# A change to a kernel

A Trainium2 kernel in raw Bass. Each change is traced through the code before it is run; then its result is given, and at the end why.

## The inputs

From the reference program:

~~~python
kernel_name = 'mk_sandwich_d1_jaxref_r8_dc7ed8'
~~~

The reference program's inputs, by name, type and shape:

~~~text
L0_attn_x: float32 [16, 256, 128]
L0_attn_Wq: float32 [8, 128, 16]
L0_attn_bq: float32 [8, 16]
L0_attn_Wk: float32 [8, 128, 16]
L0_attn_bk: float32 [8, 16]
L0_attn_Wv: float32 [8, 128, 16]
L0_attn_bv: float32 [8, 16]
L0_attn_Wc2q: float32 [8, 16, 8]
L0_attn_bc2q: float32 [8, 8]
L0_attn_Wo: float32 [128, 128]
L0_attn_bo: float32 [128]
L0_attn_g1: float32 [128]
L0_attn_beta1: float32 [128]
L0_attn_g2: float32 [128]
L0_attn_beta2: float32 [128]
L0_attn_W1: float32 [128, 512]
L0_attn_b1: float32 [512]
L0_attn_Wm: float32 [512, 8]
L0_attn_bm: float32 [8]
L0_attn_Wqo: float32 [8, 512]
L0_attn_bqo: float32 [512]
L0_attn_W2: float32 [512, 128]
L0_attn_b2: float32 [128]
L0_ffn_gate_w: float32 [128, 8]
L0_ffn_w1: float32 [8, 128, 512]
L0_ffn_b1: float32 [8, 512]
L0_ffn_w2: float32 [8, 512, 128]
L0_ffn_b2: float32 [8, 128]
~~~

## The kernel

This version passes the check below. Parts that the changes do not touch are left out, as marked.

~~~python
from contextlib import ExitStack
import concourse.bass as bass
from concourse import mybir
F32 = mybir.dt.float32
BF16 = mybir.dt.bfloat16
FP16 = mybir.dt.float16
I32 = mybir.dt.int32
ALU = mybir.AluOpType
ACT = mybir.ActivationFunctionType
AX_X = mybir.AxisListType.X
AX_XY = mybir.AxisListType.XY
P = 128
# ... lines 13 to 24 left out
):
    NB, S, C = x_d.shape
    H, _, HD = Wq.shape
    NQ = Wc2q.shape[2]
    FF = W1.shape[1]
    NE, _, EF = ew1.shape
    assert C == P and H * HD == P and S == 2 * P and FF == 4 * P and EF == 4 * P
    TPB = S // P
    NT = NB * TPB
    GT = 4
    NG = NT // GT
    NH = 2
    GH = NG // NH
    TH = NT // NH
    NX = NE + 2
    ZW = C + NX
    FC = FF // P
    EC = EF // P
    HP = H // 2
# ... lines 44 to 56 left out
    with ctx:
        def sb(name, shape, dt=F32):
            return ctx.enter_context(nc.sbuf_tensor(name, shape, dt))
        def sem(name):
            return ctx.enter_context(nc.semaphore(name))
        ps = ctx.enter_context(nc.psum_tensor("ps", [P, 8, 512], F32))
        slot = [ps[:, 2 * i:2 * i + 2, :].rearrange("p a n -> p (a n)") for i in range(3)]
        tbank = ps[:, 6, :]
        hbank = ps[:, 7, :]
# ... lines 66 to 100 left out
        w1_sb, w1T, w2_sb, b1c_bc = setup(FF), setup(FC, P), setup(FC, C), setup(FC, P)
        wqo9 = setup(FF)[0:NQ + 1, :]
        wqoT, wBT, CE = setup(FC, P), setup(P), setup(ZW)
        be1_cols, be2_cols, E0 = setup(P), setup(P), setup(NX)
# ... lines 105 to 120 left out
        n2 = sb("n2", [P, NT, 2 * H])
        inv = sb("inv", [P, NT, 2 * H])
# ... lines 123 to 130 left out
        hT = sb("hT", [P, 512])
# ... lines 132 to 141 left out
        wo_sb = sb("wo_sb", [P, C])
        vec_bc = sb("vec_bc", [P, 5, C])
        bo_bc, g1_bc, be1_bc, g2_bc, be2_bc = (vec_bc[:, i, :] for i in range(5))
        wm_sb = sb("wm_sb", [P, FC, NQ])
        b1c = sb("b1c", [P, FC])
        bm_row = sb("bm_row", [1, NQ])
        b2_row = sb("b2_row", [1, C])
        xs_d = nc.dram_tensor("sorted_rows", [NBLK * TS, ROW], F32).ap()
        e9 = sb("e9", [1, P])
        one = sb("one", [1, P])
        wA = sb("wA", [P, NQ])
        bA_bc = sb("bA_bc", [P, NQ])
        cols = sb("cols", [P, 4])
        vecs = sb("vecs", [P, NX])
        vecs_c = sb("vecs_c", [P, NX])
        wo_c = sb("wo_c", [P, C])
        be2c_bc = sb("be2c_bc", [P, C])
        M1 = sb("M1", [P, ZW])
        MB = sb("MB", [P, GT, ZW])
        bg_bc = sb("bg_bc", [P, NE + 1])
        mean_w = sb("mean_w", [P, 2])
        wA_at = sb("wA_at", [P, GH, 32])
# ... lines 164 to 171 left out
        halfpi = sb("halfpi", [P, 1])
        gb = sb("gb", [P, 5, GT, P])
# ... lines 174 to 208 left out
        small = sb("small", [P, 8])
# ... lines 210 to 253 left out
        inv_h = sem("inv_h")
        nrm_half = sem("nrm_half")
        stood = sem("stood")
# ... lines 257 to 262 stand in the diff
        post_loaded = sem("post_loaded")
        set_pe = sem("set_pe")
        set_cp = sem("set_cp")
# ... lines 266 to 292 left out
        fs = {n: sem("f_" + n) for n in (
            "bias xr xT_ps xT h_ps g y_ps yT y_tr wy st var r veps idx idxa nrm res").split()}
# ... lines 295 to 301 left out
        g_norm = gb[:, 2, 0, 0:TPB * 2 * H].rearrange("p (t h) -> p t h", t=TPB)
        g_row = gb[0:H, 3, :, :].rearrange("p t n -> p (t n)")
        g_qrow = gb[0:H, 4, :, :].rearrange("p t n -> p (t n)")
        g_cos = gb[:, 0:2, :, :].rearrange("p a t n -> p (a t n)")
# ... lines 306 to 337 left out
        PARTS = [slice(0, 2 * GT), slice(2 * GT, NT)]
# ... lines 339 to 364 left out
        def _(sp):
# ... lines 366 to 371 left out
            for h in range(H):
                sp.dma_start(bdiag[HD * h:HD * h + HD, NQ * h:NQ * h + NQ], Wc2q[h]).then_inc(bd_loaded, 16)
            sp.dma_start(w1_sb[:, :], W1).then_inc(post_loaded, 16)
            sp.dma_start(wm_sb[:, :, :], Wm.rearrange("(c p) n -> p c n", p=P)).then_inc(post_loaded, 16)
            sp.dma_start(b1c[:, :], b1.rearrange("(c p) -> p c", p=P), allow_slow_non_contiguous=True).then_inc(post_loaded, 16)
            sp.dma_start(bm_row[:, :], bm.rearrange("(a n) -> a n", a=1)).then_inc(post_loaded, 16)
            sp.dma_start(wqo9[0:NQ, :], Wqo).then_inc(post_loaded, 16)
            sp.dma_start(wqo9[NQ:NQ + 1, :], bqo.rearrange("(a n) -> a n", a=1)).then_inc(post_loaded, 16)
            sp.dma_start(w2_sb[:, :, :], W2.rearrange("(c p) n -> p c n", p=P)).then_inc(post_loaded, 16)
            sp.dma_start(b2_row[:, :], b2.rearrange("(a n) -> a n", a=1)).then_inc(post_loaded, 16)
            sp.dma_start(wo_sb[:, :], Wo).then_inc(post_loaded, 16)
            for i, v in enumerate((bo, g1, beta1, g2, beta2)):
                sp.dma_start(vec_bc[:, i, :], v.partition_broadcast(P)).then_inc(post_loaded, 16)
            sp.dma_start(gw_sb[:, :], gate_w).then_inc(post_loaded, 16)
            for v, o in ((beta2, vecs[:, NE:NE + 1]), (bo, vecs[:, NE + 1:NE + 2]), (g1, cols[:, 0:1]), (g2, cols[:, 1:2]),
                         (beta1, cols[:, 2:3])):
                sp.dma_start(o, v.rearrange("(c a) -> c a", a=1)).then_inc(post_loaded, 16)
            sp.dma_start(eb1_sb[:, :, :], eb1.rearrange("e (c p) -> p e c", p=P), allow_slow_non_contiguous=True).then_inc(post_loaded, 16)
            sp.dma_start(eb2_sb[:, :], eb2.rearrange("e p -> p e"), allow_slow_non_contiguous=True).then_inc(post_loaded, 16)
# ... lines 391 to 402 left out
            def get_qk(b):
                i = b % 3
                sp.wait_ge(qk_put[b % 2], 16 * (b // 2 + 1))
                if b >= 3:
                    sp.wait_ge(unit_ready, unit_no["log", b - 3, HP - 1] + 1)
# ... lines 408 to 411 left out
                for lo, n, first_k in ((0, 48, 0), (48, 32, 16), (80, 16, 32)):
                    sp.dma_start(cqT[i][lo:lo + n, :, :], q[0:n]).then_inc(qk_in[i], 16)
                    sp.dma_start(ckT[i][lo:lo + n, :, :], k[first_k:first_k + n]).then_inc(qk_in[i], 16)
            def get_u(b):
                i = b % 2
                sp.wait_ge(u_put[i], 32 * (b // 2 + 1))
                if b >= 2:
                    sp.wait_ge(unit_ready, unit_no["cos", b - 2, HP - 1] + 1)
                q, k = (u_d[i][s].rearrange("j (n h) s -> (j n) h s", h=H) for s in range(2))
                for lo in (0, 16):
                    sp.dma_start(uqT[i][lo:lo + 16, :, :], q).then_inc(u_in[i], 16)
# ... lines 423 to 435 left out
            def zeros(n):
                lo = z_at[0]
                z_at[0] += n
                sp.dma_start(zv[:, lo:lo + n, :], zrow[:, :].unsqueeze(1).to_broadcast([P, n, ROW])).then_inc(z_stored, 16)
# ... lines 440 to 501 left out
        def _(pool):
# ... lines 503 to 511 left out
            nc.gpsimd.memset(one[:, :], 1.0).then_inc(consts_ready, 1)
            nc.gpsimd.memset(vb[:, :, 0:H * VW].rearrange("p t (h n) -> p t h n", h=H)[:, :, :, HD:VW], 1.0).then_inc(consts_ready, 1)
            nc.gpsimd.memset(vb[:, :, H * VW:H * VW + 16], 1.0).then_inc(consts_ready, 1)
            nc.gpsimd.memset(halfpi[:, :], PI / 2).then_inc(consts_ready, 1)
            nc.gpsimd.memset(e9[:, :], 0.0).then_inc(consts_ready, 1)
            nc.gpsimd.memset(wqoT[:, :, :], 0.0).then_inc(consts_ready, 1)
            nc.gpsimd.memset(mean_at[:, :, :], 0.0).then_inc(consts_ready, 1)
            nc.gpsimd.memset(wA_at[:, :, :], 0.0).then_inc(consts_ready, 1)
            nc.gpsimd.memset(gw_at[:, :, :], 0.0).then_inc(consts_ready, 1)
            nc.gpsimd.memset(MB[:, :, :], 0.0).then_inc(consts_ready, 1)
# ... lines 522 to 524 left out
            nc.gpsimd.memset(e9.rearrange("p (r n) -> p r n", n=32)[:, :, NQ:NQ + 1], 1.0).then_inc(consts_ready, 1)
# ... lines 526 to 537 left out
            own_steps = [0]
            def chain(ins):
                own_steps[0] += 1
                ins.then_inc(pool_own, 1)
                pool.wait_ge(pool_own, own_steps[0])
            def split_qk(b):
# ... lines 544 to 553 left out
                chain(nc.gpsimd.tensor_tensor(qk_rest[:, :, :], x[:, :, :], to[:, 0:6:5, :], ALU.subtract))
                chain(nc.gpsimd.tensor_copy(to[:, 1:5:3, :], qk_rest[:, :, :]))
                nc.gpsimd.tensor_tensor(to[:, 2:4, :], qk_rest[:, :, :], to[:, 1:5:3, :], ALU.subtract).then_inc(qk_split, 1)
            def split_u(b):
                par = b % 2
                pool.wait_ge(inv_h, 1 if b < 2 * GT // TPB else 2)
# ... lines 560 to 564 left out
                by = inv[:, b * TPB:(b + 1) * TPB, :].rearrange("p t (a h) -> p (t a) h", a=2).unsqueeze(2).to_broadcast([P, 2 * TPB, NQ, H])
                chain(nc.gpsimd.tensor_tensor(u_tok.rearrange("p t (a n h) -> p (t a) n h", a=2, n=NQ), u, by, ALU.mult))
                chain(nc.gpsimd.tensor_copy(u_two[par][:, 0, :, :], u_tok[:, :, :]))
                nc.gpsimd.tensor_tensor(u_two[par][:, 1, :, :], u_tok[:, :, :], u_two[par][:, 0, :, :], ALU.subtract).then_inc(u_split, 1)
# ... lines 569 to 580 left out
            pool.wait_ge(post_loaded, 16 * 22)
            for g in range(GH):
                nc.gpsimd.tensor_copy(gw_at[:, g, 16 * g:16 * g + NE + 1], vecs[:, 0:NE + 1]).then_inc(consts_ready, 1)
            split_u(0)
            split_u(1)
            nc.gpsimd.tensor_copy(b1c_bc[:, :, :], b1c[:, :].unsqueeze(2).to_broadcast([P, FC, P])).then_inc(consts_ready, 1)
            nc.gpsimd.tensor_copy(be1_cols[:, :], cols[:, 2:3].to_broadcast([P, P])).then_inc(consts_ready, 1)
            nc.gpsimd.tensor_scalar(CE[:, 0:C], ident[:, :], -1.0 / C, None, ALU.add).then_inc(consts_ready, 1)
            def split_max(b, r):
                pool.wait_ge(unit_free, unit_no["max", b, 2 * r + 1] + 1)
                if b:
                    pool.wait_ge(turn_ps, turn_no[f"m{r}", b - 1] + 1)
                m = mxs[:, b % 2, :, 4 * r:4 * r + 4]
# ... lines 594 to 599 stand in the diff
                    split_u(b + 2)
                    split_qk(b + 2)
                if not last:
# ... lines 603 to 608 stand in the diff
            for h in range(NH):
                nc.gpsimd.memset(qe9[h][:, :, :], 0.0).then_inc(step["zero"], 1)
            nc.gpsimd.tensor_copy(srow[:, :, C + 1], tok_id[:, :]).then_inc(step["ids"], 1)
# ... lines 612 to 621 left out
            nc.gpsimd.tensor_tensor(tri_m[:, :], tri[:, :], ones[:, :], ALU.subtract).then_inc(step["ids"], 1)
# ... lines 623 to 628 left out
            def std_y(h):
# ... lines 630 to 632 left out
                nc.gpsimd.tensor_tensor(qe9[h][:, :, NQ], T(0, h), T(1, h), ALU.mult).then_inc(step["sa"], 1)
# ... lines 634 to 646 left out
            def scatter(h, lo, hi):
                pool.wait_ge(rsem["i"], h + 1)
                pool.wait_ge(step["xr"], h + 1)
                for t in range(h * TH + lo, h * TH + hi):
# ... lines 651 to 689 left out
        def _(act):
# ... lines 691 to 698 left out
            nc.scalar.copy(wT[:, :, :].rearrange("p a n -> p (a n)"), ps[:, 4, 0:2 * P]).then_inc(set_cp, 1)
            def turn_x(g):
                act.wait_ge(xnT_ps, g + 1)
                nc.scalar.copy(xnT[:, g * GT * P:(g + 1) * GT * P], ps[:, 6 + g % 2, :]).then_inc(xnT_ready, 1)
# ... lines 703 to 712 left out
            def take_qk(b, bank):
# ... lines 714 to 718 left out
                for i in range(2):
                    q = nc.scalar.activation(qk32[b % 2][:, i, :], bank[:, i * S:(i + 1) * S], ACT.Identity, bias=qk_col[:, i:i + 1])
                q.then_inc(turn_out if b >= 2 else qk_out, 1)
            def take_u(b):
# ... lines 723 to 725 left out
                nc.scalar.copy(u_turned[b % 2].rearrange("p j s -> p (j s)"), th[:, 0:2 * S]).then_inc(turn_out, 1)
            def take_max(b, r):
# ... lines 728 to 730 left out
                nc.scalar.copy(mrow[:, r, :], tb[0:H, 0:S]).then_inc(turn_out, 1)
            def roots(hh):
                act.wait_ge(nrm, hh + 1)
                nc.scalar.activation(inv[:, PARTS[hh], :], n2[:, PARTS[hh], :], ACT.Sqrt).then_inc(nrm_half, 1)
# ... lines 735 to 749 left out
            nc.scalar.copy(usq[0], ps[:, 5, :]).then_inc(step["xg"], 1)
            nc.scalar.activation(hT[:, 0:1], halfpi[:, 0:1], ACT.Sin)
            def body(b, par, first, last, slow):
                def sin(n):
                    if slow:
                        act.wait_ge(g_f, b * HP + n + 1)
                        src = g_cos
                    else:
                        act.wait_ge(unit_ready, unit_no["cos", b, n] + 1)
                        src = slot_of("cos", b, n)
# ... lines 760 to 766 stand in the diff
                    nc.scalar.activation(W[par1][:, n, :], W[par1][:, n, :], ACT.Exp).then_inc(p_ready, 1)
                def heads_out(b1):
# ... lines 769 to 774 stand in the diff
                if first and not slow:
                    take_max(0, 0)
                sin(1)
# ... lines 778 to 789 stand in the diff
                        heads_out(b - 1)
                    if n == 1 and not last:
                        take_max(b + 1, 0)
                if last:
                    exp(b, par, HP - 1)
# ... lines 795 to 797 left out
            def turn(g):
# ... lines 799 to 801 left out
                nc.scalar.copy(aT[g % 2], ps[:, 0, :]).then_inc(step["aT"], 1)
            def take_acc(h):
# ... lines 804 to 806 left out
                nc.scalar.copy(acc_s, ps[0:64, 2 + h, :]).then_inc(step["acc"], 1)
# ... lines 808 to 815 left out
            def cos(h):
                act.wait_ge(step["ang"], h + 1)
                nc.scalar.activation(qm[:, h, 3, :, :], qm[:, h, 1, :, :], ACT.Sin, bias=halfpi[:, 0:1], scale=-2 * PI).then_inc(step["cos"], 1)
            def turn_qe(g):
# ... lines 820 to 822 left out
                nc.scalar.copy(qeT[g % 2], ps[:, g % 2, 0:P]).then_inc(step["qeT"], 1)
# ... lines 824 to 919 left out
            def f_xT(i, j):
                act.wait_ge(fs["xT_ps"], DEPTH * i + j + 1)
                nc.scalar.copy(fxT[j % 2], ps[:, 0, 0:TS]).then_inc(fs["xT"], 1)
            def f_body(i, j):
                s = DEPTH * i + j
                par = j % 2
                for c in range(EC):
                    if c % 2 == 0:
                        act.wait_ge(fs["h_ps"], s * (EC // 2) + c // 2 + 1)
                    bias = fbias[:, s, c:c + 1] if isinstance(s, int) else fbias[:, bass.ds(s, 1), c:c + 1].rearrange("p s c -> p (s c)")
                    nc.scalar.activation(fg[par][:, c, :], ps[:, 1 + 2 * par + c // 2, (c % 2) * TS:(c % 2 + 1) * TS], ACT.Gelu,
                                         bias=bias).then_inc(fs["g"], 1)
# ... lines 932 to 936 left out
                bias = fbias[:, s, EC:EC + 1] if isinstance(s, int) else fbias[:, bass.ds(s, 1), EC:EC + 1].rearrange("p s c -> p (s c)")
                nc.scalar.activation(fyT[par], ps[:, 5 + 2 * par, 0:TS], ACT.Identity, bias=bias).then_inc(fs["yT"], 1)
# ... lines 939 to 943 left out
            act.wait_ge(fs["bias"], 1)
            f_loop(act, f_body)
        @block.tensor
        def _(pe):
# ... lines 948 to 954 left out
            pe.wait_ge(set_cp, 2)
# ... lines 956 to 967 left out
            nc.tensor.matmul(ps[:, 4, 384:512], one[:, :], u_row[:, :], start=True, stop=True).then_inc(set_pe, 1)
# ... lines 969 to 1007 left out
            def max_unit(b1, n):
                if n == 0:
                    pe.wait_ge(qk_in[b1 % 3], 96 * (b1 // 3 + 1))
                o = unit("max", b1, n)
                for h in range(2):
                    for qt in range(TPB):
                        c = (h * TPB + qt) * S
                        mm = nc.tensor.matmul(o[:, c:c + S], cqT[b1 % 3][0:KC, 2 * n + h, qt * P:(qt + 1) * P],
                                              ckT[b1 % 3][0:KC, 2 * n + h, :], start=True, stop=True)
                mm.then_inc(unit_ready, 1)
            def unit(kind, b1, n):
                k = unit_no[kind, b1, n]
                if k >= 3:
                    pe.wait_ge(unit_free, k - 2)
                return slot[k % 3]
            def weights_1():
                pe.wait_ge(post_loaded, 16 * 22)
                pe.wait_ge(consts_ready, 31)
                for i in range(2):
                    nc.tensor.transpose(hbank[:, i * P:(i + 1) * P], w1_sb[:, i * P:(i + 1) * P], ident[:, :])
                for i in range(FC):
# ... lines 1029 to 1040 stand in the diff
                for i in range(FC):
                    nc.tensor.matmul(hbank[:, 0:P], w2_sb[:, i, :], wqoT[:, i, :], start=(i == 0), stop=False)
# ... lines 1043 to 1053 stand in the diff
            pe.wait_ge(xnT_ready, 1)
            pe.wait_ge(wuv_ready, 2)
            make_qk(0, ps[:, 4, :])
            make_qk(1, ps[:, 5, :])
            def gate_x(g):
                h = g // GH
                return nc.tensor.matmul(ps[64 * h:64 * h + 64, 5, :], gw_at[:, g % GH, :], xnT[:, g * GT * P:(g + 1) * GT * P],
                                        start=(g % GH == 0), stop=(g % GH == GH - 1), skip_group_check=True)
# ... lines 1062 to 1076 left out
            for i in range(2):
                mm = nc.tensor.matmul(ps[0:1, 7, i * P:(i + 1) * P], small[:, 4 + i:5 + i], ident[:, :], start=True, stop=True)
            mm.then_inc(flag_all, 1)
            pe.wait_ge(v_out, NG)
            max_unit(0, 0)
            max_unit(0, 1)
# ... lines 1083 to 1087 left out
            max_unit(0, 2)
            def body(b, par, first, last, slow):
                i3 = b % 3
                def guard_unit(n):
                    pe.wait_ge(g_mask, HP * b + n + 1)
# ... lines 1093 to 1101 left out
                    pe.wait_ge(g_min, HP * b + n + 1)
# ... lines 1103 to 1133 left out
                def pv(b1, par1, g):
                    pe.wait_ge(p_ready, HP * b1 + 2 * g + 2)
                    if g == 0:
                        pe.wait_ge(h_done, b1 + 1)
                    for kt in range(TPB):
                        for j in range(4):
                            h = 4 * g + j
                            c = ((h % 2) * TPB + kt) * S
                            mm = nc.tensor.matmul(hbank[32 * j:32 * j + 32, g * S:(g + 1) * S],
                                                  vb[:, b1 * TPB + kt, h * VW:h * VW + 32],
                                                  W[par1][:, h // 2, c:c + S], start=(kt == 0), stop=(kt == 1),
                                                  skip_group_check=True)
                    if g == 1:
                        mm.then_inc(pv_done, 1)
                def heads_back(b1):
                    pe.wait_ge(h_sb, b1 + 1)
                    for tt in range(TPB):
                        for g in range(2):
                            c = (tt * 2 + g) * P
                            mm = nc.tensor.transpose(hbank[:, c:c + P], hT[:, g * S + tt * P:g * S + (tt + 1) * P], ident[:, :])
                    mm.then_inc(h_tr, 1)
                if first:
                    max_unit(0, 3)
                if first and slow:
# ... lines 1158 to 1161 left out
                if first and not slow:
# ... lines 1163 to 1167 left out
                if first:
                    weights_1()
# ... lines 1170 to 1173 left out
                if not last:
                    max_unit(b + 1, 0)
                if first:
                    weights_2()
                logit_unit(1)
# ... lines 1179 to 1185 stand in the diff
                    max_unit(b + 1, 1)
                if first:
                    weights_3()
                logit_unit(2)
                if not first:
                    pv(b - 1, 1 - par, 1)
                logit_unit(3)
                if not last:
                    turn_max(b + 1, 0)
                if not first:
# ... lines 1196 to 1204 stand in the diff
                    heads_back(b)
            either(pe, body)
            pe.wait_ge(h_done, NB + 1)
# ... lines 1208 to 1215 left out
            def out_proj(g):
# ... lines 1217 to 1219 left out
                nc.tensor.matmul(ps[:, 1, :], wo_c[:, :], aT[g % 2], start=True, stop=True).then_inc(step["y_ps"], 1)
            def of_y(g):
                first, last = g % GH == 0, g % GH == GH - 1
                pe.wait_ge(step["y"], g + 1)
                nc.tensor.matmul(ps[0:32, 2 + g // GH, :], wA_at[:, g % GH, :], xnT[:, g * GT * P:(g + 1) * GT * P],
                                 start=first, stop=last, skip_group_check=True)
                pe.wait_ge(step["ysq"], g + 1)
                nc.tensor.matmul(ps[32:64, 2 + g // GH, :], mean_at[:, g % GH, :], ysq[g % 2],
                                 start=first, stop=last, skip_group_check=True).then_inc(step["p1"], 1)
# ... lines 1229 to 1323 left out
        def _(dve):
            own_steps = [0]
            def chain(ins):
                own_steps[0] += 1
                ins.then_inc(dve_own, 1)
                dve.wait_ge(dve_own, own_steps[0])
# ... lines 1330 to 1346 left out
            def x_norm(g):
# ... lines 1348 to 1350 left out
                for i in range(GT):
                    t = g * GT + i
                    v = nc.vector.tensor_scalar(xn[g % 2][:, i, :], x_all[:, t, :], mv_all[:, 0, t:t + 1], mv_all[:, 1, t:t + 1],
                                                ALU.subtract, ALU.mult)
                v.then_inc(xn_ready, 1)
            def norm_out(g):
                dve.wait_ge(nrm_sq, g + 1)
                nc.vector.tensor_reduce(n2[:, g * GT:(g + 1) * GT, :].rearrange("p t h -> p (t h)"),
                                        usq[g % 2].rearrange("p (h n) -> p h n", n=NQ), AX_X, ALU.add).then_inc(nrm_red, 1)
            def take_u(g):
                dve.wait_ge(uv_ps, g + 1)
                nc.vector.tensor_tensor(u_sb[:, g * GT:(g + 1) * GT, :], slot[g % 2].rearrange("p (t a n) -> p t a n", t=GT, a=2)[:, :, 0, :],
                                        u_bias[:, :].unsqueeze(1).to_broadcast([P, GT, P]), ALU.add).then_inc(u_out, 1)
            def root_in(hh):
                dve.wait_ge(nrm_red, PARTS[hh].stop // GT)
                for s in range(2):
                    mn = nc.vector.tensor_reduce(small[:, 2 * hh + s:2 * hh + s + 1], n2[:, PARTS[hh], s * H:(s + 1) * H], AX_XY, ALU.min)
                mn.then_inc(flag_mins, 1)
                dve.wait_ge(flag_mins, hh + 1)
                nc.vector.tensor_scalar(n2[:, PARTS[hh], :], n2[:, PARTS[hh], :], 2e-35, None, ALU.max).then_inc(nrm, 1)
            def root_out(hh):
                lo, hi = PARTS[hh].start, PARTS[hh].stop
# ... lines 1373 to 1378 stand in the diff
                chain(nc.vector.tensor_scalar(y, y, -0.5, 1.5, ALU.mult, ALU.add))
                nc.vector.tensor_tensor(r, r, y, ALU.mult).then_inc(inv_h, 1)
            ln_stats(0)
            dve.wait_ge(qkv_loaded, 16 * 9)
            for i in range(2):
                cp = nc.vector.tensor_copy(bcol_bc[:, i, :], bcol[:, i:i + 1].to_broadcast([P, P]))
            cp.then_inc(set_cp, 1)
# ... lines 1386 to 1395 left out
            w = H * NQ
            nc.vector.tensor_copy(wuv[:, 0, :], ps[:, 5, 0:P])
            for i in range(2):
                last = nc.vector.tensor_tensor(u_row[:, i * w:(i + 1) * w], ps[0:1, 5, (2 + i) * w:(3 + i) * w], bc2q_row[:, :], ALU.add)
            last.then_inc(wuv_ready, 1)
# ... lines 1401 to 1406 left out
            for g in range(NG):
# ... lines 1408 to 1416 left out
                if g == 4:
                    root_out(0)
# ... lines 1419 to 1421 left out
            nc.vector.tensor_tensor(small[:, 4:6], small[:, 0:2], small[:, 2:4], ALU.min).then_inc(flag_all, 1)
            def top(b1, n):
                dve.wait_ge(unit_ready, unit_no["max", b1, n] + 1)
                if n % 2 == 0 and b1 >= 2:
# ... lines 1426 to 1473 stand in the diff
            nc.vector.tensor_tensor(small[0:1, 0:1], small[0:1, 6:7], small[0:1, 7:8], ALU.mult).then_inc(flag_all, 1)
            dve.wait_ge(flag_all, 4)
            nc.vector.tensor_scalar(flag[0:1, :], small[0:1, 0:1], 1.001 * EPS_COS ** 2, None, ALU.is_lt).then_inc(flag_ready, 1)
            dve.wait_ge(step["xg"], 3)
            gates_x = ps[:, 4, :].rearrange("p (i g e) -> p g i e", i=GT, e=16)
            std_gi = std0.rearrange("p (g i) -> p g i", i=GT)
            nc.vector.tensor_tensor(d2.rearrange("p (g i) -> p g i", i=GT), gates_x[:, :, :, NE], std_gi, ALU.mult)
            nc.vector.tensor_tensor(lx[:, 0, :, :].rearrange("p (g i) e -> p g i e", i=GT), gates_x[:, :, :, 0:NE],
# ... lines 1482 to 1487 stand in the diff
                    if slow:
                        mask(n)
                        guard(n)
                    dve.wait_ge(sin_ready, HP * b + n + 1)
                    if slow:
                        f = g_cos
# ... lines 1494 to 1499 stand in the diff
                    nc.vector.tensor_copy(g_row, tbank[0:H, :]).then_inc(g_rows, 1)
                    dve.wait_ge(g_rows, b + 1)
                def mask(n):
# ... lines 1503 to 1506 left out
                def guard(n):
                    k = unit_no["cos", b, n]
                    dve.wait_ge(g_ps, HP * b + n + 1)
                    nc.vector.tensor_scalar(g_cos, slot[(k + 1) % 3], 1.0, None, ALU.min).then_inc(g_min, 1)
                    dve.wait_ge(g_min, HP * b + n + 1)
                    nc.vector.tensor_tensor(g_cos, g_cos, slot[k % 3], ALU.mult).then_inc(g_f, 1)
                    dve.wait_ge(g_f, HP * b + n + 1)
# ... lines 1514 to 1517 left out
                def heads(b1):
                    v = hbank.rearrange("p (t h n) -> p t h n", t=TPB, h=H)
                    dve.wait_ge(h_tr, b1 + 2)
                    nc.vector.reciprocal(hsum[:, :, :], v[:, :, :, HD]).then_inc(h_rec, 1)
                    dve.wait_ge(h_rec, b1 + 1)
                    o = u_sb[:, b1 * TPB:(b1 + 1) * TPB, :].rearrange("p t (h d) -> p t h d", h=H)
                    nc.vector.tensor_tensor(o, v[:, :, :, 0:HD], hsum[:, :, :].unsqueeze(3).to_broadcast([P, TPB, H, HD]),
                                            ALU.mult).then_inc(h_done, 1)
                if first:
                    top(0, 2)
                    top(0, 3)
                if slow:
                    norms()
# ... lines 1531 to 1537 stand in the diff
                if first:
                    weights_2()
                logits(1)
                if not last:
                    top(b + 1, 1)
                if first:
                    root_out(1)
                logits(2)
                if first:
                    weights_3()
                logits(3)
                if not first:
                    heads(b - 1)
# ... lines 1551 to 1558 stand in the diff
            dve.wait_ge(h_done, NB + 1)
            def over_q(v):
                return v.unsqueeze(2).to_broadcast([P, TH, NQ])
            def first_sum(g):
                dve.wait_ge(step["y_ps"], g + 1)
                y = xnT[:, g * GT * P:(g + 1) * GT * P]
                nc.vector.scalar_tensor_tensor(y, ps[:, 1, :], vecs_c[:, NE + 1:NE + 2], y, ALU.add, ALU.add).then_inc(step["y"], 1)
# ... lines 1566 to 1568 left out
            def angle(h):
                q, a = qm[:, h, 0, :, :], qm[:, h, 1, :, :]
                dve.wait_ge(step["ra"], h + 1)
                chain(nc.vector.tensor_tensor(q.rearrange("p (g i) n -> p g i n", i=GT), turned(h, 0, NQ),
                                              T(1, h).rearrange("p (g i) -> p g i", i=GT).unsqueeze(3).to_broadcast([P, GH, GT, NQ]), ALU.mult))
                nc.vector.tensor_tensor(q, q, bA_bc[:, :].unsqueeze(1).to_broadcast([P, TH, NQ]), ALU.add).then_inc(step["q8"], 1)
            def fold(h):
# ... lines 1576 to 1579 left out
                chain(nc.vector.scalar_tensor_tensor(a, q, 0.125, a, ALU.mult, ALU.subtract))
                chain(nc.vector.scalar_tensor_tensor(a, a, -1.0, a, ALU.mult, ALU.max))
                nc.vector.tensor_scalar(a, a, 0.5, None, ALU.min).then_inc(step["ang"], 1)
            def queries(h):
# ... lines 1584 to 1587 left out
                nc.vector.tensor_tensor(qe9[h][:, :, 0:NQ], qm[:, h, 2, :, :], over_q(qe9[h][:, :, NQ]), ALU.mult).then_inc(step["qe"], 1)
            def weigh(g):
                for p in range(2):
                    t = g * GT + 2 * p
                    dve.wait_ge(step["zsq"], 2 * g + p + 1)
                    z = zview(g, 0, ZW)[:, p]
                    nc.vector.tensor_tensor(u_sb[:, t:t + 2, :], z[:, :, 0:C], g2_bc.unsqueeze(1).to_broadcast([P, 2, C]), ALU.mult)
                    nc.vector.tensor_copy(ex[:, t:t + 2, :], z[:, :, C:ZW]).then_inc(step["t"], 1)
# ... lines 1596 to 1598 left out
            def var_o(h):
# ... lines 1600 to 1608 left out
                nc.vector.tensor_scalar(T(4, h), T(16, h), bg_bc[:, NE:NE + 1], None, ALU.add).then_inc(step["vc"], 1)
# ... lines 1610 to 1615 left out
            def logits(h):
                lo, lw = lx[:, 0, h * TH:(h + 1) * TH, :], lx[:, 1, h * TH:(h + 1) * TH, :]
# ... lines 1618 to 1646 left out
            def var_x(h):
                chain(nc.vector.tensor_tensor(T(12, h), T(10, h), T(10, h), ALU.mult))
                dve.wait_ge(step["sqx"], GH)
                nc.vector.scalar_tensor_tensor(T(6, h), T(17, h), LN_EPS, T(12, h), ALU.add, ALU.subtract).then_inc(step["vd"], 1)
            def best(h):
                lo, d, pick = lx[:, 0, h * TH:(h + 1) * TH, :], rt[:, 1, h * TH:(h + 1) * TH, :], rt[:, 2, h * TH:(h + 1) * TH, :]
                top, first = (rs[:, i, h * TH:(h + 1) * TH] for i in range(2))
# ... lines 1654 to 1681 left out
            def weight_in(h):
                d = rt[:, 1, h * TH:(h + 1) * TH, :]
                dve.wait_ge(step["rd"], h + 1)
                nc.vector.tensor_tensor(d, d, T(7, h).unsqueeze(2).to_broadcast([P, TH, NE]), ALU.mult).then_inc(rsem["e"], 1)
# ... lines 1686 to 1688 left out
            def weight_out(h):
                dve.wait_ge(rsem["s"], h + 1)
                chain(nc.vector.tensor_reduce(rs[:, 0, h * TH:(h + 1) * TH], rt[:, 1, h * TH:(h + 1) * TH, :], AX_X, ALU.add))
                nc.vector.reciprocal(srow[:, h * TH:(h + 1) * TH, C], rs[:, 0, h * TH:(h + 1) * TH]).then_inc(step["xr"], 1)
# ... lines 1693 to 1784 left out
            nc.vector.sem_inc(fs["bias"], 1)
# ... lines 1786 to 1809 left out
            def f_finish(i, j):
# ... lines 1811 to 1818 left out
                for t in range(RS):
                    add = nc.vector.scalar_tensor_tensor(fres[j][:, t, :], frow[j][:, t, 0:C], frow[j][:, t, C + 3:C + 4], fwy[par][:, t, :],
# ... lines 1821 to 1852 left out
~~~

## The check

Each version is built for the chip and then run in the instruction-level simulator with its race detector on. The run must end, and the outputs must be finite and agree with the reference within bounds. A version can fail by a data race, a semaphore race, a deadlock, NaN or inf, wrong values, a read of memory that it has not written, or a refusal by the build. The simulator fills memory that was never written with NaN and refuses most reads of bytes that still belong to an earlier tile.

## Change 1, to the kernel above

~~~diff
--- before.py
+++ after.py
@@ -257,6 +257,8 @@
         qkv_loaded = sem("qkv_loaded")
         w_pe = sem("w_pe")
         w_dve = sem("w_dve")
+        w_act = sem("w_act")
+        inv_rec = sem("inv_rec")
         dve_own = sem("dve_own")
         pool_own = sem("pool_own")
         bd_loaded = sem("bd_loaded")
@@ -594,6 +596,19 @@
                 nc.gpsimd.tensor_copy(mtok[:, r, :, 0, :], m).then_inc(m_split, 1)
                 pool.wait_ge(m_split, 4 * b + 2 * r + 1)
                 nc.gpsimd.tensor_tensor(mtok[:, r, :, 1, :], m, mtok[:, r, :, 0, :], ALU.subtract).then_inc(m_split, 1)
+            def root_out():
+                lo, hi = PARTS[1].start, PARTS[1].stop
+                r, n = inv[:, PARTS[1], :], n2[:, PARTS[1], :]
+                y = gb[:, 4, :, :].rearrange("p a n -> p (a n)")[:, lo * 2 * H:hi * 2 * H].rearrange("p (t h) -> p t h", h=2 * H)
+                pool.wait_ge(inv_rec, 1)
+                chain(nc.gpsimd.tensor_tensor(y, r, r, ALU.mult))
+                chain(nc.gpsimd.tensor_tensor(y, y, n, ALU.mult))
+                chain(nc.gpsimd.tensor_scalar(y, y, -0.5, 1.5, ALU.mult, ALU.add))
+                nc.gpsimd.tensor_tensor(r, r, y, ALU.mult).then_inc(inv_h, 1)
+                pool.wait_ge(w_act, 3)
+                for g in range(GH):
+                    wa = nc.gpsimd.tensor_scalar(wA_at[:, g, g * NQ:(g + 1) * NQ], wA[:, :], cols[:, 0:1], None, ALU.mult)
+                wa.then_inc(set_cp, 1)
             def body(b, par, first, last, slow):
                 split_max(b, 1)
                 if b + 2 < NB:
@@ -603,6 +618,8 @@
                     split_max(b + 1, 0)
                 xb = x_all[:, b * TPB:(b + 1) * TPB, :]
                 nc.gpsimd.tensor_tensor(xb, xb, mv_all[:, 0, b * TPB:(b + 1) * TPB].unsqueeze(2).to_broadcast([P, TPB, C]), ALU.subtract)
+                if first:
+                    root_out()
             split_max(0, 0)
             batches(pool, body, False)
             pool.wait_ge(h_done, NB + 1)
@@ -760,7 +777,7 @@
                     if n == 0 and b >= 2:
                         act.wait_ge(pv_done, b)
                     if n == 0 and b == 1:
-                        act.wait_ge(set_cp, 4)
+                        act.wait_ge(set_cp, 5)
                     nc.scalar.activation(W[par][:, n, :], src, ACT.Sin, scale=PI * (1 - 1e-6)).then_inc(sin_ready, 1)
                 def exp(b1, par1, n):
                     act.wait_ge(unit_free, unit_no["log", b1, n] + 1)
@@ -769,6 +786,28 @@
                     act.wait_ge(pv_done, b1 + 2)
                     act.wait_ge(h_tr, b1 + 1)
                     nc.scalar.copy(hT[:, :], hbank).then_inc(h_sb, 1)
+                def weights(k):
+                    act.wait_ge(w_pe, k)
+                    if k == 1:
+                        nc.scalar.activation(vecs[:, NE + 1:NE + 2], hbank[:, 320:321], ACT.Identity, bias=vecs[:, NE + 1:NE + 2])
+                        nc.scalar.copy(w1T[:, 0:2, :].rearrange("p c n -> p (c n)"), hbank[:, 0:256])
+                        cp = nc.scalar.copy(wqoT.rearrange("p c (r n) -> p c r n", n=32)[:, :, :, 0:NQ + 1],
+                                            hbank[:, 256:256 + FC * 16].rearrange("p (c n) -> p c n", n=16)[:, :, 0:NQ + 1].unsqueeze(2).to_broadcast(
+                                                [P, FC, 4, NQ + 1]))
+                    if k == 2:
+                        nc.scalar.copy(vecs_c[:, :], hbank[:, 256:256 + NX])
+                        cp = nc.scalar.copy(w1T[:, 2:4, :].rearrange("p c n -> p (c n)"), hbank[:, 0:256])
+                    if k == 3:
+                        nc.scalar.copy(CE[:, C:ZW], hbank[:, 256:256 + NX])
+                        nc.scalar.copy(bg_bc[:, :], hbank[:, 320:320 + NE + 1])
+                        nc.scalar.copy(wA[:, :], hbank[:, 272:272 + NQ])
+                        cp = nc.scalar.copy(wBT[:, :], hbank[:, 0:P])
+                    if k == 4:
+                        nc.scalar.copy(bA_bc[:, :], hbank[:, 336:336 + NQ])
+                        for i in range(GT):
+                            r = slice(32 * i, 32 * i + NQ + 1)
+                            cp = nc.scalar.copy(MB[r, i, :], hbank[r, 0:ZW])
+                    cp.then_inc(set_cp if k == 4 else w_act, 1)
                 if first and slow:
                     take_max(0, 0)
                 sin(0)
@@ -778,12 +817,18 @@
                 take_max(b, 1)
                 sin(2)
                 sin(3)
+                if first:
+                    weights(1)
                 if b + 2 < NB:
                     take_qk(b + 2, tbank)
                 if not first:
                     exp(b - 1, 1 - par, HP - 1)
                 for n in range(HP - 1):
                     exp(b, par, n)
+                    if first:
+                        weights(n + 2)
+                    if first and n == HP - 2:
+                        nc.scalar.activation(hT[:, 0:1], halfpi[:, 0:1], ACT.Sin)
                     if n == 0 and b + 2 < NB:
                         take_u(b + 2)
                     if n == 1 and not first:
@@ -1029,12 +1074,16 @@
                     nc.tensor.transpose(hbank[:, 256 + i * 16:256 + i * 16 + NQ + 1], wqo9[:, i * P:(i + 1) * P], ident[0:NQ + 1, 0:NQ + 1])
                 nc.tensor.matmul(hbank[:, 320:321], wo_sb[:, :], bv_col[:, :], start=True, stop=True).then_inc(w_pe, 1)
             def weights_2():
-                pe.wait_ge(w_dve, 1)
+                for i in range(FC):
+                    nc.tensor.matmul(hbank[:, 336:336 + NQ], b1c_bc[:, i, :], wm_sb[:, i, :], start=(i == 0), stop=False, skip_group_check=True)
+                nc.tensor.matmul(hbank[:, 336:336 + NQ], one[:, :], bm_row[:, :], start=False, stop=False, skip_group_check=True)
+                pe.wait_ge(w_act, 1)
                 for i in range(2, FC):
                     nc.tensor.transpose(hbank[:, (i - 2) * P:(i - 1) * P], w1_sb[:, i * P:(i + 1) * P], ident[:, :])
                 nc.tensor.matmul(hbank[:, 256:256 + NX], CE[:, 0:C], vecs[:, :], start=True, stop=True).then_inc(w_pe, 1)
             def weights_3():
-                pe.wait_ge(w_dve, 2)
+                pe.wait_ge(w_act, 2)
+                pe.wait_ge(w_dve, 1)
                 nc.tensor.matmul(hbank[:, 256:256 + NX], CE[:, 0:C], E0[:, :], start=True, stop=True)
                 for i in range(FC):
                     nc.tensor.matmul(hbank[:, 272:272 + NQ], w1T[:, i, :], wm_sb[:, i, :], start=(i == 0), stop=(i == FC - 1))
@@ -1043,11 +1092,8 @@
                 nc.tensor.matmul(hbank[:, 0:P], b2_row[:, :], e9[:, :], start=False, stop=True)
                 nc.tensor.matmul(hbank[:, 320:320 + NE + 1], be2_cols[:, :], vecs_c[:, 0:NE + 1], start=True, stop=True).then_inc(w_pe, 1)
             def weights_4():
-                pe.wait_ge(w_dve, 3)
-                for i in range(FC):
-                    nc.tensor.matmul(hbank[:, 256:256 + NQ], b1c_bc[:, i, :], wm_sb[:, i, :], start=(i == 0), stop=False)
-                nc.tensor.matmul(hbank[:, 256:256 + NQ], one[:, :], bm_row[:, :], start=False, stop=False)
-                nc.tensor.matmul(hbank[:, 256:256 + NQ], be1_cols[:, :], wA[:, :], start=False, stop=True)
+                pe.wait_ge(w_act, 3)
+                nc.tensor.matmul(hbank[:, 336:336 + NQ], be1_cols[:, :], wA[:, :], start=False, stop=True, skip_group_check=True)
                 nc.tensor.matmul(hbank[:, 0:ZW], wBT[:, :], CE[:, :], start=True, stop=True).then_inc(w_pe, 1)
             turn_x(0)
             turn_x(1)
@@ -1179,7 +1225,7 @@
                 if b + 2 < NB:
                     turn_u(b + 2)
                 if b == 1:
-                    pe.wait_ge(set_cp, 4)
+                    pe.wait_ge(set_cp, 5)
                 if not first:
                     pv(b - 1, 1 - par, 0)
                 if not last:
@@ -1196,9 +1242,10 @@
                     heads_back(b - 1)
                 if not last:
                     max_unit(b + 1, 2)
-                    max_unit(b + 1, 3)
                 if first:
                     weights_4()
+                if not last:
+                    max_unit(b + 1, 3)
                 if last:
                     pv(b, par, 0)
                     pv(b, par, 1)
@@ -1373,6 +1420,9 @@
                 r = inv[:, PARTS[hh], :]
                 y = gb[:, 4, :, :].rearrange("p a n -> p (a n)")[:, lo * 2 * H:hi * 2 * H].rearrange("p (t h) -> p t h", h=2 * H)
                 dve.wait_ge(nrm_half, hh + 1)
+                if hh:
+                    nc.vector.reciprocal(r, r).then_inc(inv_rec, 1)
+                    return
                 chain(nc.vector.reciprocal(r, r))
                 chain(nc.vector.tensor_tensor(y, r, r, ALU.mult))
                 chain(nc.vector.tensor_tensor(y, y, n2[:, PARTS[hh], :], ALU.mult))
@@ -1426,48 +1476,24 @@
                     dve.wait_ge(m_split, 4 * (b1 - 2) + n + 2)
                 src = slot_of("max", b1, n).rearrange("p (h t k) -> p t h k", h=2, t=TPB)
                 nc.vector.tensor_reduce(mxs[:, b1 % 2, :, 2 * n:2 * n + 2], src, AX_X, ALU.max, negate=True).then_inc(unit_free, 1)
-            before_batches = own_steps[0] + 1
-            def weights_1():
-                own_steps[0] = before_batches
-                dve.wait_ge(w_pe, 1)
-                nc.vector.tensor_tensor(b2_row[:, :], b2_row[:, :], be1_bc[0:1, :], ALU.add)
-                nc.vector.tensor_tensor(vecs[:, NE + 1:NE + 2], vecs[:, NE + 1:NE + 2], hbank[:, 320:321], ALU.add)
-                nc.vector.tensor_copy(w1T[:, 0:2, :].rearrange("p c n -> p (c n)"), hbank[:, 0:256])
-                nc.vector.tensor_copy(wqoT.rearrange("p c (r n) -> p c r n", n=32)[:, :, :, 0:NQ + 1],
-                                      hbank[:, 256:256 + FC * 16].rearrange("p (c n) -> p c n", n=16)[:, :, 0:NQ + 1].unsqueeze(2).to_broadcast(
-                                          [P, FC, 4, NQ + 1])).then_inc(w_dve, 1)
-                nc.vector.tensor_reduce(mean_w[:, 0:1], wo_sb[:, :], AX_X, ALU.add)
-                chain(nc.vector.tensor_reduce(mean_w[:, 1:2], be2_bc, AX_X, ALU.add))
-                chain(nc.vector.tensor_scalar(mean_w[:, :], mean_w[:, :], 1.0 / C, None, ALU.mult))
-                nc.vector.tensor_scalar(wo_c[:, :], wo_sb[:, :], mean_w[:, 0:1], None, ALU.subtract)
-                nc.vector.tensor_scalar(be2c_bc[:, :], be2_bc, mean_w[:, 1:2], None, ALU.subtract)
             def weights_2():
-                dve.wait_ge(w_pe, 2)
-                chain(nc.vector.tensor_copy(vecs_c[:, :], hbank[:, 256:256 + NX]))
+                dve.wait_ge(w_act, 2)
                 nc.vector.tensor_scalar(E0[:, 2:NX], vecs_c[:, 0:NE], cols[:, 1:2], None, ALU.mult)
                 nc.vector.tensor_scalar(E0[:, 0:1], cols[:, 1:2], 1.0 / C, None, ALU.mult)
                 nc.vector.tensor_scalar(E0[:, 1:2], vecs_c[:, NE:NE + 1], cols[:, 1:2], 2.0 / C, ALU.mult, ALU.mult)
-                nc.vector.tensor_copy(be2_cols[:, :], vecs_c[:, NE:NE + 1].to_broadcast([P, P]))
-                nc.vector.tensor_copy(w1T[:, 2:4, :].rearrange("p c n -> p (c n)"), hbank[:, 0:256]).then_inc(w_dve, 1)
+                nc.vector.tensor_copy(be2_cols[:, :], vecs_c[:, NE:NE + 1].to_broadcast([P, P])).then_inc(w_dve, 1)
             def weights_3():
-                dve.wait_ge(w_pe, 3)
-                nc.vector.tensor_copy(CE[:, C:ZW], hbank[:, 256:256 + NX])
-                nc.vector.tensor_copy(wBT[:, :], hbank[:, 0:P])
-                chain(nc.vector.tensor_copy(bg_bc[:, :], hbank[:, 320:320 + NE + 1]))
-                nc.vector.tensor_copy(wA[:, :], hbank[:, 272:272 + NQ]).then_inc(w_dve, 1)
-                dve.wait_ge(w_dve, 3)
+                dve.wait_ge(w_act, 3)
                 nc.vector.tensor_scalar(bg_bc[:, NE:NE + 1], bg_bc[:, NE:NE + 1], 1.0 / C, LN_EPS, ALU.mult, ALU.add)
                 nc.vector.tensor_scalar(M1[:, :], CE[:, :], cols[:, 0:1], None, ALU.mult).then_inc(set_cp, 1)
-            def weights_4():
-                dve.wait_ge(w_pe, 4)
-                for g in range(GH):
-                    nc.vector.tensor_scalar(wA_at[:, g, g * NQ:(g + 1) * NQ], wA[:, :], cols[:, 0:1], None, ALU.mult)
-                nc.vector.tensor_copy(bA_bc[:, :], hbank[:, 256:256 + NQ])
-                for i in range(GT):
-                    r = slice(32 * i, 32 * i + NQ + 1)
-                    mb = nc.vector.tensor_copy(MB[r, i, :], hbank[r, 0:ZW])
-                mb.then_inc(set_cp, 1)
             chain(nc.vector.reciprocal(std0[:, :], mv_all[:, 1, :]))
+            dve.wait_ge(post_loaded, 16 * 22)
+            nc.vector.tensor_tensor(b2_row[:, :], b2_row[:, :], be1_bc[0:1, :], ALU.add)
+            nc.vector.tensor_reduce(mean_w[:, 0:1], wo_sb[:, :], AX_X, ALU.add)
+            chain(nc.vector.tensor_reduce(mean_w[:, 1:2], be2_bc, AX_X, ALU.add))
+            chain(nc.vector.tensor_scalar(mean_w[:, :], mean_w[:, :], 1.0 / C, None, ALU.mult))
+            nc.vector.tensor_scalar(wo_c[:, :], wo_sb[:, :], mean_w[:, 0:1], None, ALU.subtract)
+            nc.vector.tensor_scalar(be2c_bc[:, :], be2_bc, mean_w[:, 1:2], None, ALU.subtract)
             dve.wait_ge(flag_all, 2)
             nc.vector.tensor_reduce(small[0:1, 6:8], ps[0:1, 7, 0:2 * P].rearrange("p (a n) -> p a n", a=2), AX_X, ALU.min).then_inc(flag_all, 1)
             dve.wait_ge(flag_all, 3)
@@ -1482,6 +1508,7 @@
                                     std_gi.unsqueeze(3).to_broadcast([P, NG, GT, NE]), ALU.mult).then_inc(step["xg"], 1)
             top(0, 0)
             top(0, 1)
+            before_batches = own_steps[0]
             def body(b, par, first, last, slow):
                 def weight(n):
                     f = slot_of("cos", b, n)
@@ -1494,6 +1521,8 @@
                     nc.vector.scalar_tensor_tensor(W[par][:, n, :], W[par][:, n, :], 10.0, f, ALU.add, ALU.mult).then_inc(unit_free, 1)
                 def norms():
                     t0 = b * TPB
+                    if t0 >= PARTS[1].start:
+                        dve.wait_ge(inv_h, 2)
                     nc.vector.scalar_tensor_tensor(g_norm, n2[:, t0:t0 + TPB, :], EPS_COS ** -0.5, inv[:, t0:t0 + TPB, :],
                                                    ALU.mult, ALU.mult).then_inc(g_src, 1)
                     dve.wait_ge(g_tr, b + 1)
@@ -1531,7 +1560,7 @@
                 for n in range(HP):
                     weight(n)
                 if first:
-                    weights_1()
+                    own_steps[0] = before_batches
                 logits(0)
                 if not last:
                     top(b + 1, 0)
@@ -1551,8 +1580,6 @@
                 if not last:
                     top(b + 1, 2)
                     top(b + 1, 3)
-                if first:
-                    weights_4()
                 if last:
                     heads(b)
             either(dve, body)
~~~

### Trace

1. Hunks in order.
 - New semaphores `w_act`, `inv_rec`.
 - Pool gains `root_out()`: gb[:,4], inv, n2, wA_at; increments inv_h and set_cp. It is called when `first`.
 - ACT and PE waits on set_cp go from 4 to 5.
 - ACT gains `weights(1..4)`, evacuating hbank (PSUM bank 7) into vecs, w1T, wqoT, vecs_c, CE, bg_bc, wA, wBT, bA_bc, MB. A dummy Sin writes hT[:,0:1].
 - PE `weights_2` begins the bA sum at hbank[:,336:336+NQ] before its wait; `weights_4` adds the last term there. `weights_4` moves before `max_unit(b + 1, 3)`.
 - DVE `root_out(1)` stops after the reciprocal; DVE weight work shrinks, with its constant part moved before the batches. `norms` waits on inv_h.

2. set_cp count. The printed setup increments are the ACT wT copy and the DVE bcol copy, so 2 (`pe.wait_ge(set_cp, 2)`). Then come M1 on DVE, `weights(4)` on ACT and wA_at on Pool: 5 in all. The waits for 5 need all of them, so no subset can meet them.

3. w_act order. Increments come from ACT only, at k=1,2,3, each on the last instruction of its group. The Trainium skill gives ScalarE a strict FIFO queue. PE waits 1, 2, 3; DVE waits 2, 3; Pool waits 3. w_dve now has one increment, after be2_cols, and `weights_3` on PE waits for it. E0 and be2_cols are therefore written before PE reads them, and b2_row is written earlier on the same DVE queue.

4. Is there a deadlock in batch 0? PE: weights_1, max(1,0), weights_2 (w_act 1), logit 1, max(1,1), weights_3 (w_act 2, w_dve 1), logits 2 and 3, max(1,2), weights_4 (w_act 3), max(1,3). ACT: sins, weights(1), exp 0, weights(2), exp 1, weights(3), exp 2, weights(4). DVE: weight units, logits 0, weights_2 (w_act 2), logits 1, root_out(1), logits 2, weights_3 (w_act 3).
 - weights(2) needs logits 0 and weights_2 of PE, both earlier. weights(3) needs logits 1 and weights_3 of PE. weights(4) needs logits 2 and weights_4 of PE.
 - Pool needs inv_rec (DVE, after top(1,1)) and w_act 3. Its preceding split_u(2) needs only inv_h 1.
 - No cycle appears in the printed lines.

5. inv, second half. DVE reciprocal → inv_rec → Pool chained steps → inv_h 2. `split_u(b)` for b ≥ 2·GT/TPB = 4 waits for 2, and the first such call is split_u(4) in Pool's body(2), after root_out. The slow `norms` now waits for 2 from tile 8. The y scratch is columns 128..255 of gb[:,4], with NT=16 implied by PARTS and H=8 inferred from the layout. g_qrow shares it on the slow path only; the lines writing g_qrow are left out. No finding is drawn.

6. Operand legality. Pool touches gb, inv, n2, wA, cols, wA_at, all SBUF. ACT reads PSUM and writes SBUF. The MB slices start at partitions 0, 32, 64, 96. bias=vecs[:,NE+1] is a [P,1] pointer and is loaded, since weights_1 waited post_loaded before w_pe reached 1. wqoT and MB were zeroed on Pool before consts_ready 31 as far as the printed memsets show.

7. DVE chain counts. `own_steps[0] = before_batches` resets for the second trace of the body. root_out(1) no longer chains, so the batches add no printed chain steps and the count stays consistent. The moved DVE block waits post_loaded 16·22 before reading wo_sb and vec_bc.

8. Is hbank written while ACT reads it? weights_1 ends with `then_inc(w_pe, 1)`, on which ACT reads hbank[:,0:256], [256:320] and [320:321]. PE then runs max_unit(1,0) and enters weights_2, whose new matmuls into 336.. stand before `pe.wait_ge(w_act, 1)`. The bytes are disjoint (321 < 336), but bank and quadrants are the same. max_unit(1,0) may wait for a slot that DVE frees after a sin; that does not order it after ACT's weights(1). The Trainium skill's PSUM page says two engines on one bank × quadrant at once collide even at disjoint columns. A conflict is possible on timing; whether the two overlap depends on how far ACT has come.

9. Does the bA sum survive to weights_4? With FC=4:
 - weights_2: i=0 has `start=True` and clears the bank's bits, setting those of columns 336..336+NQ-1. i=1..3 and the bm_row matmul accumulate, leaving b1·Wm + bm there. `stop=False` holds the group open in intent only.
 - still weights_2: `nc.tensor.matmul(hbank[:, 256:256 + NX], CE[:, 0:C], vecs[:, :], start=True, stop=True)`. Its output has 128 partitions, so all four quadrants. By the PSUM rule, start clears has_written over the entire 2 KiB bank, not just 256..; the data at 336 stays but its bits are now clear.
 - weights_3: 256.. with start=True, 272.. with start=(i==0), 0:P with start=(i==0), 320.. with start=True. Four further clears, and none writes 336: the 272 group ends at 272+NQ, and the 320 group ends at 320+NE+1, which must not exceed 336 for the layout to hold. No bit at 336 is set again.
 - weights_4: `nc.tensor.matmul(hbank[:, 336:336 + NQ], be1_cols[:, :], wA[:, :], start=False, stop=True, skip_group_check=True)`. Bits clear, so it overwrites instead of adding. The old version had all three parts consecutive in weights_4 with no other start between, so its sum was whole.
 `skip_group_check=True` silences a check; it does not keep bits.

10. Consequence. `nc.scalar.copy(bA_bc[:, :], hbank[:, 336:336 + NQ])` takes only beta1·wA. The terms b1·Wm and bm are lost. `angle` adds bA_bc to q, and `cos` takes the cosine of a full-turn multiple of the derived angle, so a missing bias shifts the queries for every row. The values stay finite. Only b1 and bm both zero would hide it; the inputs are not printed.

11. hT and the remaining places. The dummy Sin into hT[:,0:1] sits in batch 0, before any heads_out copy into hT. In weights_4 the MB matmul at 0:ZW starts after the 336 matmul; it clears bits but not data, and ZW stays below 336 if the layout holds. This closes.

12. Weighing. The lost partial sum of step 9 holds on every schedule, because all its matmuls are on the one PE queue, whose matmuls run in program order. The bank overlap of step 8 depends on timing or on the detector working by bank, and would be reported earlier if it is seen. No deadlock or refusal shows. The forecast is a run that ends with finite outputs that disagree with the reference, a bank conflict being the second candidate.

Verdict before the run: it gives wrong values (chance of passing: 9 in 100).

### Result

The version failed with a data race.

~~~text
PsumBankConflict: PSUM bank conflict (core 0): PE WRITE(ps) and the earlier Activation READ(ps) both use PSUM bank 7, partitions 0-31, and nothing orders them: the earlier instruction is Activation instruction #53 and engine PE is only synchronized with Activation instructions through #49.
Prior Instruction I-2667 : ACT TensorCopy out=[dt.float32@big_set+6656:[[8192, 128], [32, 16], [1, 9]]] in=[dt.float32@ps_set+3840:[[4096, 128], [16, 4], [0, 4], [1, 9]]]  update:S[w_act]++1
Current Instruction I-6374 :  PE Matmult out=[dt.float32@ps_set+3920:[[4096, 128], [1, 8]]] in=[dt.float32@wm_sb_set:[[32, 128], [1, 8]], dt.float32@big_set+5632:[[8192, 128], [1, 128]]] start_tensor_calc=True stop_tensor_calc=False tile_size=(128, 128) tile_position=(0, 0) 
~~~

## Trying a fix

Steps 8 and 9 found the two halves. PE I-6374 writes `ps_set+3920`, column 336 of bank 7, while I-2667, the `wqoT` copy from `ps_set+3840`, is Activation #53 and PE has synchronized only through #49. Later starts also clear its bits. The whole sum belongs after `w_act` 3.

~~~diff
--- before.py
+++ after.py
@@ -1075,7 +1075,4 @@
                 nc.tensor.matmul(hbank[:, 320:321], wo_sb[:, :], bv_col[:, :], start=True, stop=True).then_inc(w_pe, 1)
             def weights_2():
-                for i in range(FC):
-                    nc.tensor.matmul(hbank[:, 336:336 + NQ], b1c_bc[:, i, :], wm_sb[:, i, :], start=(i == 0), stop=False, skip_group_check=True)
-                nc.tensor.matmul(hbank[:, 336:336 + NQ], one[:, :], bm_row[:, :], start=False, stop=False, skip_group_check=True)
                 pe.wait_ge(w_act, 1)
                 for i in range(2, FC):
@@ -1094,5 +1091,8 @@
             def weights_4():
                 pe.wait_ge(w_act, 3)
-                nc.tensor.matmul(hbank[:, 336:336 + NQ], be1_cols[:, :], wA[:, :], start=False, stop=True, skip_group_check=True)
+                for i in range(FC):
+                    nc.tensor.matmul(hbank[:, 336:336 + NQ], b1c_bc[:, i, :], wm_sb[:, i, :], start=(i == 0), stop=False)
+                nc.tensor.matmul(hbank[:, 336:336 + NQ], one[:, :], bm_row[:, :], start=False, stop=False)
+                nc.tensor.matmul(hbank[:, 336:336 + NQ], be1_cols[:, :], wA[:, :], start=False, stop=True)
                 nc.tensor.matmul(hbank[:, 0:ZW], wBT[:, :], CE[:, :], start=True, stop=True).then_inc(w_pe, 1)
             turn_x(0)
~~~

Every PE write to bank 7 in weights_2 to weights_4 now follows the ACT reads of the previous group, and the three parts of the bA sum stand together with no other start between them. The later start at 0:ZW clears bits, not data. No semaphore count changes. The remaining risk is a second fault that the first hid, such as Pool's gb scratch against g_qrow on the slow path, or an order that rests on left-out lines. Chance of passing: 80 in 100.

The patched version passed the check.

The pass confirms that the patch cures the bank conflict; the patched version was not run on a chip. Putting the sum back together also removes the clears between its parts, but no run tested that fault alone. The patch gives up one part of the change, the early start of the b1 and `bm_row` sum. The ACT and Pool work stays. The slow-path risk in the forecast rests on left-out lines.

## Why change 1 failed

The PSUM page of the Trainium skill gives both rules: TensorE and ScalarE must be kept apart by bank × quadrant, disjoint columns included, and a start clears has_written over the whole bank in the quadrants that its matmul writes. Before the change, `pe.wait_ge(w_dve, 3)` protected the sum and nothing stood between its parts. On a chip an overlap of such a pair was measured as `PSUM_COLLISION` with wrong reads; this pair itself was not run on one.

The trace in hindsight. Step 8 found the exact pair: "The bytes are disjoint (321 < 336), but bank and quadrants are the same." Its closing words, "A conflict is possible on timing", hold for a collision on a chip, but the detector's report does not depend on timing. Step 12 went wrong in making the forecast depend on it and ranking the fault below step 9. The check has a race detector on, and step 8 had already shown that the `unit_free` wait does not order PE behind `weights(1)`. An unordered pair is enough, and it comes before any wrong value could be compared.

Step 9's second fault is sound by the skill's `first_mm` rule, but its effect was not seen, since the run stopped first.

Step 5 miscounted. `PARTS` does not imply NT=16: the 512 columns of `ps[:, 4, :]` split as `(i g e)` with i=4 and e=16 give NG=8, and `if g == 4` inside `for g in range(NG)` agrees, so NT is 32. With H=8 the scratch `y` is columns 128..511 of `gb[:, 4]`, not 128..255; this has no part in the failure.

To carry over. When a matmul is moved ahead of a wait, check whether another engine may still read or write any column of that PSUM bank and quadrant. If no semaphore path orders the two, count it as a certain report by the race detector, ahead of any wrong value. Then check that no other start in the same bank and quadrants falls between the parts of the moved sum.
